# A change to a kernel

A Trainium2 kernel in Tile for eight cores. Each change is traced through the code before it is run; then its result is given, and at the end why.

## The inputs

From the reference program:

~~~python
kernel_name = 'mk_seq_postln_d1_jaxref_r4_80f470'
~~~

The reference program's inputs, by name, type and shape, before any split over the cores:

~~~text
L0_attn_x: bfloat16 [1, 4096, 256]
L0_attn_Wq: bfloat16 [256, 256]
L0_attn_Aq: bfloat16 [256, 8]
L0_attn_Bq: bfloat16 [8, 256]
L0_attn_Wk: bfloat16 [256, 256]
L0_attn_Ak: bfloat16 [256, 8]
L0_attn_Bk: bfloat16 [8, 256]
L0_attn_Wv: bfloat16 [256, 256]
L0_attn_Av: bfloat16 [256, 8]
L0_attn_Bv: bfloat16 [8, 256]
L0_attn_Wp: bfloat16 [256, 256]
L0_ffn_Wg: bfloat16 [256, 8]
L0_ffn_W1: bfloat16 [8, 256, 1024]
L0_ffn_b1: bfloat16 [8, 1024]
L0_ffn_W2: bfloat16 [8, 1024, 256]
L0_ffn_b2: bfloat16 [8, 256]
~~~

## The kernel

This version passes the check below. Lines that stand in the diff are not repeated here, as marked.

~~~python
import numpy as np
import ml_dtypes
import concourse.bass as bass
import concourse.tile as tile
from concourse import mybir
F32 = mybir.dt.float32
BF16 = mybir.dt.bfloat16
U32 = mybir.dt.uint32
# ... lines 9 to 48 stand in the diff
        cst = sb("cst")
        big = sb("big")
        xin = sb("xin", 2)
        wk = sb("wk", 2)
        ppool = sb("ppool", 4)
# ... lines 54 to 102 stand in the diff
            for e in range(0, 8, 2):
# ... lines 104 to 131 stand in the diff
                for ki in range(2):
                    nc.vector.tensor_copy(
                        wT[n][:, ki, :].rearrange("p (s g a d) -> p s g a d", s=2, g=2, a=4),
# ... lines 135 to 158 stand in the diff
                    nc.tensor.matmul(ps[:], lhsT=wT["q"][:, k, s * 128:(s + 1) * 128], rhs=xlT[:, k, :], start=(k == 0), stop=(k == 1))
                for q in range(4):
# ... lines 161 to 187 stand in the diff
                for kt in range(8 * qt):
                    for s in range(2):
                        for a in range(4):
                            if kt < WIN[8 * s + 2 * a + g]:
                                nd[g].append((s, kt, a))
            n = max(len(nd[0]), len(nd[1]))
            for i in range(0, n, 4):
                groups.append((None, [nd[0][i:i + 4], nd[1][i:i + 4]]))
            for s in range(2):
                for r in range(8):
                    kt = 8 * qt + r
# ... lines 199 to 255 stand in the diff
            mv = wk.tile([128, 2], F32, name="mv")
            nc.vector.bn_aggr(out=mv[:], in_=st[:])
            rs = wk.tile([128, 1], F32, name="rs")
            nc.vector.tensor_scalar(out=rs[:], in0=mv[:, 1:2], scalar1=1e-5, scalar2=None, op0=ALU.add)
            nc.gpsimd.tensor_tensor(out=rs[:], in0=rs[:], in1=eps[:], op=ALU.pow)
            nc.vector.tensor_scalar(out=dst, in0=src, scalar1=mv[:, 0:1], scalar2=rs[:], op0=ALU.subtract, op1=ALU.mult)
        srun = ctile([128, 4, 8], BF16, "srun")
        b1T = ctile([128, 64], F32, "b1T")
        st_qt = {}
        def post(qt, O):
            o0 = wk.tile([128, 272], F32, name="o0")
            nc.vector.tensor_copy(o0[:], O[0][:, 0:272])
            o1 = wk.tile([128, 16, 17], F32, name="o1")
            nc.vector.tensor_tensor(out=o1[:].rearrange("p h d -> p (h d)"), in0=o0[:], in1=O[1][:, 0:272], op=ALU.add)
            rl = wk.tile([128, 16], F32, name="rl")
# ... lines 271 to 292 stand in the diff
            lg = wk.tile([128, 8], F32, name="lg")
            nc.vector.tensor_copy(lg[:], ps[:, 0:8])
            v8 = wk.tile([128, 8], F32, name="v8")
            i8 = wk.tile([128, 8], U32, name="i8")
            nc.vector.max(out=v8[:], in_=lg[:])
            nc.vector.max_index(out=i8[:], in_max=v8[:], in_values=lg[:])
            i8f = wk.tile([128, 2], F32, name="i8f")
# ... lines 300 to 306 stand in the diff
            with tc.collective(replica_groups=GROUP, shared_outs=[allh[:]], sems=1) as cc:
                (recv,) = cc.sems
                cc.remote_dma_broadcast_einops(allh[:], ohs[:], remote_sem=recv, repeat="R p f -> S p R f")
                cc.wait_inc(recv, 16, acquire=[allh[:]])
            df = wk.tile([128, 1], F32, name="df")
            nc.vector.tensor_tensor(out=df[:], in0=v8[:, 1:2], in1=v8[:, 0:1], op=ALU.subtract)
            nc.gpsimd.tensor_tensor(out=df[:], in0=econ[:], in1=df[:], op=ALU.pow)
            gt = wk.tile([128, 2], F32, name="gt")
            nc.vector.tensor_scalar(out=gt[:, 0:1], in0=df[:], scalar1=1.0, scalar2=None, op0=ALU.add)
            nc.vector.reciprocal(gt[:, 0:1], gt[:, 0:1])
            nc.vector.tensor_tensor(out=gt[:, 1:2], in0=df[:], in1=gt[:, 0:1], op=ALU.mult)
            wf = wk.tile([128, 8], F32, name="wf")
            nc.vector.tensor_scalar(out=wf[:], in0=oh[:, 0, :], scalar1=gt[:, 0:1], scalar2=None, op0=ALU.mult)
            nc.vector.scalar_tensor_tensor(out=wf[:], in0=oh[:, 1, :], scalar=gt[:, 1:2], in1=wf[:], op0=ALU.mult, op1=ALU.add)
            sq = wk.tile([128, 8], BF16, name="sq")
            with nc.allow_low_precision(reason="counts up to 8 are exact"):
                nc.vector.tensor_reduce(out=sq[:], in_=allh[:].rearrange("p c e -> p e c"), op=ALU.add, axis=AX.X)
            if qt == 0:
                nc.vector.tensor_copy(srun[:, 0], sq[:])
# ... lines 326 to 334 stand in the diff
                nc.tensor.matmul(ps[:, 0:8], lhsT=ones_b, rhs=srun[:, qt - 1], start=False, stop=True)
# ... lines 336 to 349 stand in the diff
            for e in range(8):
                for cb in range(2):
                    ps = pM.tile([128, 512], F32, name="mm")
                    for c in range(4):
                        for k in range(2):
                            hc = (cb * 4 + c) * 128
# ... lines 356 to 368 stand in the diff
            with tc.collective(replica_groups=GROUP, shared_outs=[ob8[:]], sems=1) as cc:
                (recv,) = cc.sems
# ... lines 371 to 388 stand in the diff
~~~

## The check

Each version is built for the chip and then run in the instruction-level simulator with its race detector on. The run must end, and the outputs must be finite and agree with the reference within bounds. A version can fail by a data race, a semaphore race, a deadlock, NaN or inf, wrong values, a read of memory that it has not written, or a refusal by the build. The simulator fills memory that was never written with NaN and refuses most reads of bytes that still belong to an earlier tile. Tile gives a tile its slot at its first write; tiles of one tag take their slots in the order in which the code first writes them, while other ready work may be reordered; a deadlock over slots is found when the kernel is built. The race detector takes semaphore waits and drains, with what follows from them, as order. Queue order serves between TensorE's matmuls and transposes, except in the row-tile case below; on another engine it does not order a compute instruction's write after an earlier compute instruction's read, whatever the distance. It also counts as data races, when nothing orders them, two engines on one PSUM bank and 32-partition quadrant, reads included; two matmuls from different row tiles of one tiling mode into one bank and quadrant; and two Pool instructions in which different Q7 cores both read or both write the same 16 partitions, the cores being counted from each operand's start partition. A wait on an engine's compute instruction covers its earlier compute instructions. Most reads of SBUF or PSUM bytes last written under another tensor's name are refused, padding included.

## Change 1, to the kernel above

~~~diff
--- before.py
+++ after.py
@@ -9,40 +9,71 @@
 ALU = mybir.AluOpType
 ACT = mybir.ActivationFunctionType
 AX = mybir.AxisListType
+ENG = mybir.EngineType
 GROUP = [list(range(8))]
 T, D, H, E, HID = 4096, 256, 16, 8, 1024
 CAP = 1076.0
 SLOPES = [2.0 ** (-0.5 * (i + 1)) for i in range(H)]
-WIN = [min(32, int(np.ceil(100.0 / s / 128.0))) for s in SLOPES]
+WIN = [min(32, int(np.ceil(87.4 / s / 128.0))) for s in SLOPES]
 def input_shard_spec():
     return {}
+class Fill:
+    def __init__(self):
+        self.items, self.now = [], 0
+    def add(self, gen):
+        it = [gen, 0]
+        self.items.append(it)
+        return it
+    def step(self, budget):
+        self.now += 1
+        while budget > 0:
+            it = next((i for i in self.items if i[1] <= self.now), None)
+            if it is None:
+                return
+            budget -= self.pull(it)
+    def pull(self, it):
+        try:
+            r = next(it[0])
+        except StopIteration:
+            self.items.remove(it)
+            return 0
+        if r < 0:
+            it[1] = self.now - r
+            return 0
+        return r
+    def drain(self, it):
+        while it in self.items:
+            self.pull(it)
+    def drain_all(self):
+        while self.items:
+            self.drain(self.items[0])
 def kernel(tc, ins, outs):
     nc = tc.nc
     bf = ml_dtypes.bfloat16
     pid = nc.partition_id()
     x, out = ins["L0_attn_x"], outs[0]
-    ident_np = np.eye(128, dtype=np.float32)
-    c_ident = nc.inline_tensor(ident_np, name="c_ident")
     p = np.arange(128)[:, None]
     t16 = np.arange(16)[None, :]
-    mask_np = np.stack([(8 * t16 + c >= p) for c in range(8)]).astype(bf)
-    c_mask = nc.inline_tensor(np.ascontiguousarray(mask_np), name="c_mask")
+    mc_np = np.zeros((8, 128, 24), np.float32)
+    for c in range(8):
+        mc_np[c, :, :16] = (8 * t16 + c >= p)
+        mc_np[c, :, 16:16 + c] = 1.0
+    c_mc = nc.inline_tensor(mc_np.astype(bf), name="c_mc")
     j = (np.arange(32)[None, :] * 128 + np.arange(128)[:, None]).astype(np.float64)
     w_np = np.exp(-j[:, :, None] * np.array(SLOPES)[None, None, :])
     w_np = np.where(w_np < 1.2e-38, 0.0, w_np).astype(np.float32).reshape(128, 512)
+    cb_np = np.zeros((128, 128 + 264), np.float32)
+    cb_np[:, 0:128] = np.eye(128)
+    cb_np[:, 128:256] = (np.arange(128)[:, None] < np.arange(128)[None, :])
+    cb_np[:, 256:384] = 1.0
+    for a in range(4):
+        cb_np[:, 384 + a] = ((np.arange(128) % 64) // 16 == a)
+    c_b = nc.inline_tensor(cb_np.astype(bf), name="c_b")
     c_w = nc.inline_tensor(w_np.astype(bf), name="c_w")
-    misc_np = np.zeros((128, 128 + 128 + 8 + 8), np.float32)
-    misc_np[:, :128] = (np.arange(128)[:, None] < np.arange(128)[None, :])
-    misc_np[:, 128:256] = 1.0
-    for a in range(4):
-        misc_np[:, 256 + a] = ((np.arange(128) % 64) // 16 == a)
-    c_misc = nc.inline_tensor(misc_np.astype(bf), name="c_misc")
-    cless_np = np.zeros((8, 128, 8), np.float32)
-    for c in range(8):
-        cless_np[c, :, :c] = 1.0
-    c_cless = nc.inline_tensor(cless_np, name="c_cless")
-    iota_np = np.tile(np.arange(8, dtype=np.float32)[None], (128, 1))
-    c_iota = nc.inline_tensor(iota_np, name="c_iota")
+    cf_np = np.zeros((128, 136), np.float32)
+    cf_np[:, 0:128] = np.eye(128)
+    cf_np[:, 128:136] = np.arange(8)[None]
+    c_f = nc.inline_tensor(cf_np, name="c_f")
     from contextlib import ExitStack
     with ExitStack() as es:
         sb = lambda name, bufs=1: es.enter_context(tc.sbuf_pool(name=name, bufs=bufs))
@@ -54,49 +85,59 @@
         pS = es.enter_context(tc.psum_pool(name="pS", bufs=2))
         pO = es.enter_context(tc.psum_pool(name="pO", bufs=1))
         pM = es.enter_context(tc.psum_pool(name="pM", bufs=2))
+        es.enter_context(tc.manual_schedule(engines={ENG.PE, ENG.Activation}))
         def ctile(shape, dt, name):
             return cst.tile(shape, dt, name=name)
-        ident = ctile([128, 128], F32, "ident")
-        nc.sync.dma_start(out=ident[:], in_=c_ident[:, :])
+        cb = ctile([128, 392], BF16, "cb")
+        nc.sync.dma_start(out=cb[:], in_=c_b[:, :])
+        identb, ustrict, ones_b, bdm = cb[:, 0:128], cb[:, 128:256], cb[:, 256:384], cb[:, 384:388]
+        xl = ctile([128, 4, 256], BF16, "xl")
+        xq = x[0].rearrange("(q t c) d -> c t q d", t=128, c=8)
+        xv = x[0].rearrange("(m k p) d -> m p k d", p=128, k=8)
+        xp = [None] * 4
         wnat = {}
-        for i, n in enumerate("qkvp"):
+        for n in "qkvp":
             wnat[n] = ctile([128, 2, 256], BF16, "wn" + n)
-            (nc.sync, nc.scalar)[i % 2].dma_start(
-                out=wnat[n][:], in_=ins["L0_attn_W" + n][:, :].rearrange("(k p) i -> p k i", p=128))
         anat = ctile([128, 2, 3, 8], BF16, "anat")
         bnat = ctile([8, 3, 256], BF16, "bnat")
-        with nc.allow_non_contiguous_dma(reason="small lora factors"):
-            for i, n in enumerate("qkv"):
-                nc.scalar.dma_start(out=anat[:, :, i, :], in_=ins["L0_attn_A" + n][:, :].rearrange("(k p) r -> p k r", p=128))
-                nc.scalar.dma_start(out=bnat[:, i, :], in_=ins["L0_attn_B" + n][:, :])
-        xv = x[0].rearrange("(m k p) d -> m p k d", p=128, k=8)
-        xp = [None] * 4
-        def load_piece(m):
+        def load_w(eng, n):
+            eng.dma_start(out=wnat[n][:], in_=ins["L0_attn_W" + n][:, :].rearrange("(k p) i -> p k i", p=128))
+        def load_ab(eng, i):
+            with nc.allow_non_contiguous_dma(reason="small lora factors"):
+                eng.dma_start(out=anat[:, :, i, :], in_=ins["L0_attn_A" + "qkv"[i]][:, :].rearrange("(k p) r -> p k r", p=128))
+                eng.dma_start(out=bnat[:, i, :], in_=ins["L0_attn_B" + "qkv"[i]][:, :])
+        def load_piece(m, halves=1):
             xp[m] = xin.tile([128, 8, 256], BF16, name="xp")
-            nc.sync.dma_start(out=xp[m][:], in_=xv[m])
-        load_piece(0)
-        xl = ctile([128, 4, 256], BF16, "xl")
-        xq = x[0].rearrange("(q t c) d -> c t q d", t=128, c=8)
+            n = 8 // halves
+            for h in range(halves):
+                nc.sync.dma_start(out=xp[m][:, h * n:(h + 1) * n], in_=xv[m][:, h * n:(h + 1) * n])
+        load_ab(nc.scalar, 1)
+        load_w(nc.scalar, "k")
+        load_ab(nc.gpsimd, 0)
+        xp[0] = xin.tile([128, 8, 256], BF16, name="xp")
+        nc.sync.dma_start(out=xp[0][:, 0:4], in_=xv[0][:, 0:4])
+        load_w(nc.scalar, "q")
         nc.sync.dma_start(out=xl[:], in_=xq[bass.ds(pid, 1)].rearrange("o t q d -> (o t) q d"))
-        mask = ctile([128, 16], BF16, "mask")
-        nc.scalar.dma_start(out=mask[:], in_=c_mask[bass.ds(pid, 1)].rearrange("o p t -> (o p) t"))
+        load_ab(nc.gpsimd, 2)
+        load_w(nc.scalar, "v")
         wtab = ctile([128, 32, 16], BF16, "wtab")
         nc.scalar.dma_start(out=wtab[:], in_=c_w[:, :].rearrange("p (k h) -> p k h", h=16))
-        misc = ctile([128, 272], BF16, "misc")
-        nc.scalar.dma_start(out=misc[:], in_=c_misc[:, :])
-        ustrict, ones_b, bdm = misc[:, 0:128], misc[:, 128:256], misc[:, 256:260]
-        cless = ctile([128, 8], F32, "cless")
-        nc.scalar.dma_start(out=cless[:], in_=c_cless[bass.ds(pid, 1)].rearrange("o p t -> (o p) t"))
-        iota8 = ctile([128, 8], F32, "iota8")
-        nc.scalar.dma_start(out=iota8[:], in_=c_iota[:, :])
+        nc.sync.dma_start(out=xp[0][:, 4:8], in_=xv[0][:, 4:8])
+        mc = ctile([128, 24], BF16, "mc")
+        nc.gpsimd.dma_start(out=mc[:], in_=c_mc[bass.ds(pid, 1)].rearrange("o p t -> (o p) t"))
+        mask, cless = mc[:, 0:16], mc[:, 16:24]
+        load_w(nc.sync, "p")
         load_piece(1)
+        cf = ctile([128, 136], F32, "cf")
+        nc.sync.dma_start(out=cf[:], in_=c_f[:, :])
+        ident, iota8 = cf[:, 0:128], cf[:, 128:136]
         wg = ctile([128, 2, 8], BF16, "wg")
         b1n = ctile([64, 128], BF16, "b1n")
         b2n = ctile([8, 256], BF16, "b2n")
         with nc.allow_non_contiguous_dma(reason="small"):
-            nc.scalar.dma_start(out=wg[:], in_=ins["L0_ffn_Wg"][:, :].rearrange("(k p) e -> p k e", p=128))
-        nc.scalar.dma_start(out=b1n[:], in_=ins["L0_ffn_b1"][:, :].rearrange("e (c p) -> (e c) p", p=128))
-        nc.scalar.dma_start(out=b2n[:], in_=ins["L0_ffn_b2"][:, :])
+            nc.sync.dma_start(out=wg[:], in_=ins["L0_ffn_Wg"][:, :].rearrange("(k p) e -> p k e", p=128))
+        nc.sync.dma_start(out=b1n[:], in_=ins["L0_ffn_b1"][:, :].rearrange("e (c p) -> (e c) p", p=128))
+        nc.sync.dma_start(out=b2n[:], in_=ins["L0_ffn_b2"][:, :])
         w1 = big.tile([128, 8, 2, 1024], BF16, name="w1")
         w2 = big.tile([128, 8, 8, 256], BF16, name="w2")
         def load_ffn():
@@ -104,28 +145,31 @@
                 nc.sync.dma_start(out=w1[:, e:e + 2], in_=ins["L0_ffn_W1"][e:e + 2].rearrange("e (k p) h -> p e k h", p=128))
             for e in range(0, 8, 2):
                 nc.sync.dma_start(out=w2[:, e:e + 2], in_=ins["L0_ffn_W2"][e:e + 2].rearrange("e (c p) d -> p e c d", p=128))
-        identb = ctile([128, 128], BF16, "identb")
-        nc.vector.tensor_copy(identb[:], ident[:])
         wgf = ctile([128, 2, 8], F32, "wgf")
-        nc.vector.tensor_copy(wgf[:], wg[:])
         eps = ctile([128, 1], F32, "eps")
         nc.vector.memset(eps[:], -0.5)
         econ = ctile([128, 1], F32, "econ")
         nc.vector.memset(econ[:], float(np.e))
+        warm = ctile([128, 1], F32, "warm")
+        nc.scalar.activation(out=warm[:], in_=eps[:], func=ACT.Exp)
+        KT = [big.tile([128, 4096], BF16, name="KT%d" % s) for s in range(2)]
+        V = big.tile([128, 32, 16, 17], BF16, name="V")
+        Qbd = [big.tile([128, 4, 4, 128], BF16, name="Qbd%d" % s) for s in range(2)]
+        pdiag = [big.tile([128, 2, 4, 128], BF16, name="pd%d" % i) for i in range(8)]
         aT = ctile([8, 3, 256], BF16, "aT")
-        for i in range(3):
-            ps = pM.tile([128, 512], F32, name="mm")
-            for k in range(2):
-                nc.tensor.matmul(ps[0:8, k * 128:(k + 1) * 128], lhsT=anat[:, k, i, :], rhs=identb[:], start=True, stop=True)
+        wT = {n: ctile([128, 2, 256], BF16, "wT" + n) for n in "qkvp"}
+        def prep_a(i):
+            ps = pM.tile([128, 512], F32, name="mm")
+            for k in range(2):
+                nc.tensor.matmul(ps[0:8, k * 128:(k + 1) * 128], lhsT=anat[:, k, i, :], rhs=identb, start=True, stop=True)
             nc.vector.tensor_scalar(out=aT[:, i, :], in0=ps[0:8, 0:256], scalar1=2.0, scalar2=None, op0=ALU.mult)
-        wT = {}
-        for i, n in enumerate("qkvp"):
-            wT[n] = ctile([128, 2, 256], BF16, "wT" + n)
+        def prep_w(n):
+            i = "qkvp".index(n)
             ps = pM.tile([128, 512], F32, name="mm")
             for ki in range(2):
                 for ko in range(2):
                     o = ps[:, ki * 256 + ko * 128: ki * 256 + (ko + 1) * 128]
-                    nc.tensor.matmul(o, lhsT=wnat[n][:, ko, ki * 128:(ki + 1) * 128], rhs=identb[:], start=True, stop=(n == "p"), skip_group_check=True)
+                    nc.tensor.matmul(o, lhsT=wnat[n][:, ko, ki * 128:(ki + 1) * 128], rhs=identb, start=True, stop=(n == "p"), skip_group_check=True)
                     if n != "p":
                         nc.tensor.matmul(o, lhsT=bnat[:, i, ki * 128:(ki + 1) * 128], rhs=aT[:, i, ko * 128:(ko + 1) * 128], start=False, stop=True, skip_group_check=True)
             if n in "qk":
@@ -135,24 +179,18 @@
                         ps[:, ki * 256:(ki + 1) * 256].rearrange("p (s a g d) -> p s g a d", s=2, g=2, a=4))
             else:
                 nc.vector.tensor_copy(wT[n][:], ps[:].rearrange("p (k o) -> p k o", k=2))
-        KT = [big.tile([128, 4096], BF16, name="KT%d" % s) for s in range(2)]
-        V = big.tile([128, 32, 16, 17], BF16, name="V")
-        Qbd = [big.tile([128, 4, 4, 128], BF16, name="Qbd%d" % s) for s in range(2)]
-        pdiag = [big.tile([128, 2, 4, 128], BF16, name="pd%d" % i) for i in range(8)]
-        for i in range(8):
-            nc.gpsimd.memset(pdiag[i][:], 0.0)
-        nc.gpsimd.tensor_copy(V[:, :, :, 16], wtab[:])
-        def transposes(dst, srcs):
-            for n0 in range(0, len(srcs), 4):
-                for k in range(2):
-                    ps = pM.tile([128, 512], BF16, name="mm")
-                    nn = min(4, len(srcs) - n0)
-                    for n in range(nn):
-                        nc.tensor.transpose(ps[:, n * 128:(n + 1) * 128], srcs[n0 + n][:, k * 128:(k + 1) * 128], identb[:])
-                    nc.vector.tensor_copy(dst[:, k, n0 * 128:(n0 + nn) * 128], ps[:, 0:nn * 128])
+        def tr4(dst, srcs):
+            nn = len(srcs)
+            for k in range(2):
+                ps = pM.tile([128, 512], BF16, name="mm")
+                for n in range(nn):
+                    nc.tensor.transpose(ps[:, n * 128:(n + 1) * 128], srcs[n][:, k * 128:(k + 1) * 128], identb)
+                nc.vector.tensor_copy(dst[:, k, 0:nn * 128], ps[:, 0:nn * 128])
+                yield 270
         def do_q():
             xlT = big.tile([128, 2, 512], BF16, name="xlT")
-            transposes(xlT, [xl[:, q, :] for q in range(4)])
+            yield from tr4(xlT, [xl[:, q, :] for q in range(4)])
+            prep_w("q")
             for s in range(2):
                 ps = pM.tile([128, 512], F32, name="mm")
                 for k in range(2):
@@ -161,27 +199,34 @@
                     nc.vector.tensor_tensor(
                         out=Qbd[s][:, q], in0=ps[:, q * 128:(q + 1) * 128].unsqueeze(1).to_broadcast([128, 4, 128]),
                         in1=bdm.unsqueeze(2).to_broadcast([128, 4, 128]), op=ALU.mult)
-        def project(m):
-            xT = big.tile([128, 2, 1024], BF16, name="xT")
-            transposes(xT, [xp[m][:, k, :] for k in range(8)])
-            for nb in range(2):
-                for s in range(2):
-                    ps = pM.tile([128, 512], F32, name="mm")
+                yield 530
+        def project(m, nb, mid=None):
+            xT = big.tile([128, 2, 512], BF16, name="xT%d" % nb)
+            yield from tr4(xT, [xp[m][:, nb * 4 + k, :] for k in range(4)])
+            if mid:
+                mid()
+            for s in range(2):
+                ps = pM.tile([128, 512], F32, name="mm")
+                for k in range(2):
+                    nc.tensor.matmul(ps[:], lhsT=wT["k"][:, k, s * 128:(s + 1) * 128], rhs=xT[:, k, :], start=(k == 0), stop=(k == 1))
+                nc.vector.tensor_copy(KT[s][:, m * 1024 + nb * 512: m * 1024 + (nb + 1) * 512], ps[:])
+                kdone[2 * m + nb] = kdone.get(2 * m + nb, 0) + 1
+                yield 530
+            for kk in range(0, 4, 2):
+                ps = pM.tile([128, 512], F32, name="mm")
+                for z in range(2):
                     for k in range(2):
-                        nc.tensor.matmul(ps[:], lhsT=wT["k"][:, k, s * 128:(s + 1) * 128], rhs=xT[:, k, nb * 512:(nb + 1) * 512], start=(k == 0), stop=(k == 1))
-                    nc.vector.tensor_copy(KT[s][:, m * 1024 + nb * 512: m * 1024 + (nb + 1) * 512], ps[:])
-                for kk in range(nb * 4, nb * 4 + 4, 2):
-                    ps = pM.tile([128, 512], F32, name="mm")
-                    for z in range(2):
-                        for k in range(2):
-                            nc.tensor.matmul(ps[:, z * 256:(z + 1) * 256], lhsT=xT[:, k, (kk + z) * 128:(kk + z + 1) * 128], rhs=wT["v"][:, k, :], start=(k == 0), stop=(k == 1))
-                    kt = m * 8 + kk
-                    for z in range(2):
-                        nc.vector.tensor_tensor(
-                            out=V[:, kt + z, :, 0:16], in0=ps[:, z * 256:(z + 1) * 256].rearrange("p (h d) -> p h d", h=16),
-                            in1=wtab[:, kt + z, :].unsqueeze(2).to_broadcast([128, 16, 16]), op=ALU.mult)
-        def attention(qt):
-            O = [pO.tile([128, 512], F32, name="O%d" % u) for u in range(2)]
+                        nc.tensor.matmul(ps[:, z * 256:(z + 1) * 256], lhsT=xT[:, k, (kk + z) * 128:(kk + z + 1) * 128], rhs=wT["v"][:, k, :], start=(k == 0), stop=(k == 1))
+                kt = m * 8 + nb * 4 + kk
+                for z in range(2):
+                    nc.vector.tensor_tensor(
+                        out=V[:, kt + z, :, 0:16], in0=ps[:, z * 256:(z + 1) * 256].rearrange("p (h d) -> p h d", h=16),
+                        in1=wtab[:, kt + z, :].unsqueeze(2).to_broadcast([128, 16, 16]), op=ALU.mult)
+                yield 530
+        fill = Fill()
+        proj = {}
+        kdone = {}
+        def attention_groups(qt):
             groups = []
             nd = [[], []]
             for g in range(2):
@@ -199,57 +244,69 @@
                     a0 = [a for a in range(4) if kt < WIN[8 * s + 2 * a + 1]]
                     if a0:
                         groups.append((r, [[(s, kt, a) for a in a0], [(s, kt, a) for a in a0]]))
-            started = [False, False]
             total = sum(len(b) for _, bl in groups for b in bl)
-            done = 0
-            def av(r, bl, P):
-                nonlocal done
+            st = {"started": [False, False], "done": 0, "total": total, "O": None, "qt": qt}
+            return [(st, r, bl, i == len(groups) - 1) for i, (r, bl) in enumerate(groups)]
+        def do_qk(st, r, bl, last):
+            qt = st["qt"]
+            for b in bl:
+                for (s, kt, a) in b:
+                    f = proj.get(kt // 4)
+                    while f is not None and f in fill.items and kdone.get(kt // 4, 0) < 2:
+                        fill.pull(f)
+            S = pS.tile([128, 2, 512], F32, name="S")
+            wd = 128 if r is None else 128 - 16 * r
+            c0 = 128 - wd
+            i = [0, 0]
+            while i[0] < len(bl[0]) or i[1] < len(bl[1]):
                 for g in range(2):
-                    for i, (s, kt, a) in enumerate(bl[g]):
-                        h = 8 * s + 2 * a + g
-                        done += 1
-                        for u in range(2):
-                            nc.tensor.matmul(O[u][:, h * 17:(h + 1) * 17], lhsT=P[64 * u:64 * u + 64, g, i, :], rhs=V[64 * u:64 * u + 64, kt, h, :],
-                                             start=not started[u], stop=(done == total), skip_group_check=True)
-                            started[u] = True
-            pend = None
-            di = 0
-            for r, bl in groups:
-                S = pS.tile([128, 2, 512], F32, name="S")
-                wd = 128 if r is None else 128 - 16 * r
-                c0 = 128 - wd
+                    if i[g] >= len(bl[g]):
+                        continue
+                    s, kt, a = bl[g][i[g]]
+                    e = i[g] + 1
+                    while e < len(bl[g]) and bl[g][e][:2] == (s, kt) and bl[g][e][2] == bl[g][e - 1][2] + 1:
+                        e += 1
+                    nc.tensor.matmul(S[:, g, i[g] * wd:e * wd].rearrange("p (n w) -> p n w", w=wd),
+                                     lhsT=KT[s][64 * g:64 * g + 64, kt * 128:(kt + 1) * 128],
+                                     rhs=Qbd[s][64 * g:64 * g + 64, qt, a:a + e - i[g], c0:128], start=True, stop=True, skip_group_check=True)
+                    i[g] = e
+            return S
+        def do_exp(S, st, r, bl, last):
+            wd = 128 if r is None else 128 - 16 * r
+            c0 = 128 - wd
+            if r is None:
+                P = ppool.tile([128, 2, 4, 128], BF16, name="P")
+            else:
+                P = pdiag[r]
+            lens = [len(b) for b in bl]
+            if lens[0] == lens[1]:
+                nb = lens[0]
+                nc.scalar.activation(out=P[:, :, 0:nb, c0:128], in_=S[:, :, 0:nb * wd].rearrange("p g (n w) -> p g n w", w=wd), func=ACT.Exp, scale=0.25)
+            else:
                 for g in range(2):
-                    i = 0
-                    while i < len(bl[g]):
-                        s, kt, a = bl[g][i]
-                        e = i + 1
-                        while e < len(bl[g]) and bl[g][e][:2] == (s, kt) and bl[g][e][2] == bl[g][e - 1][2] + 1:
-                            e += 1
-                        nc.tensor.matmul(S[:, g, i * wd:e * wd].rearrange("p (n w) -> p n w", w=wd),
-                                         lhsT=KT[s][64 * g:64 * g + 64, kt * 128:(kt + 1) * 128],
-                                         rhs=Qbd[s][64 * g:64 * g + 64, qt, a:a + e - i, c0:128], start=True, stop=True, skip_group_check=True)
-                        i = e
-                if r is None:
-                    P = ppool.tile([128, 2, 4, 128], BF16, name="P")
-                else:
-                    P = pdiag[r]
-                lens = [len(b) for b in bl]
-                if lens[0] == lens[1]:
-                    nb = lens[0]
-                    nc.scalar.activation(out=P[:, :, 0:nb, c0:128], in_=S[:, :, 0:nb * wd].rearrange("p g (n w) -> p g n w", w=wd), func=ACT.Exp, scale=0.25)
-                else:
-                    for g in range(2):
-                        if lens[g]:
-                            nc.scalar.activation(out=P[:, g, 0:lens[g], c0:128], in_=S[:, g, 0:lens[g] * wd].rearrange("p (n w) -> p n w", w=wd), func=ACT.Exp, scale=0.25)
-                if r is not None:
-                    nb = lens[0]
-                    dg = P[:, :, 0:nb, c0:c0 + 16]
-                    nc.gpsimd.tensor_tensor(out=dg, in0=dg, in1=mask[:].unsqueeze(1).unsqueeze(1).to_broadcast([128, 2, nb, 16]), op=ALU.mult)
-                if pend is not None:
-                    av(*pend)
-                pend = (r, bl, P)
-            av(*pend)
-            return O
+                    if lens[g]:
+                        nc.scalar.activation(out=P[:, g, 0:lens[g], c0:128], in_=S[:, g, 0:lens[g] * wd].rearrange("p (n w) -> p n w", w=wd), func=ACT.Exp, scale=0.25)
+            if r is not None:
+                nb = lens[0]
+                dg = P[:, :, 0:nb, c0:c0 + 16]
+                nc.gpsimd.tensor_tensor(out=dg, in0=dg, in1=mask.unsqueeze(1).unsqueeze(1).to_broadcast([128, 2, nb, 16]), op=ALU.mult)
+            return P
+        def do_av(P, st, r, bl, last):
+            for b in bl:
+                for (s, kt, a) in b:
+                    f = proj.get(kt // 4)
+                    if f is not None and f in fill.items:
+                        fill.drain(f)
+            if st["O"] is None:
+                st["O"] = [pO.tile([128, 512], F32, name="O%d" % u) for u in range(2)]
+            for g in range(2):
+                for i, (s, kt, a) in enumerate(bl[g]):
+                    h = 8 * s + 2 * a + g
+                    st["done"] += 1
+                    for u in range(2):
+                        nc.tensor.matmul(st["O"][u][:, h * 17:(h + 1) * 17], lhsT=P[64 * u:64 * u + 64, g, i, :], rhs=V[64 * u:64 * u + 64, kt, h, :],
+                                         start=not st["started"][u], stop=(st["done"] == st["total"]), skip_group_check=True)
+                        st["started"][u] = True
         def layernorm(src, dst):
             st = wk.tile([128, 6], F32, name="st")
             nc.vector.bn_stats(out=st[:], in_=src)
@@ -271,22 +328,28 @@
             nc.vector.reciprocal(rl[:], o1[:, :, 16])
             on = wk.tile([128, 16, 16], BF16, name="on")
             nc.vector.tensor_tensor(out=on[:], in0=o1[:, :, 0:16], in1=rl[:].unsqueeze(2).to_broadcast([128, 16, 16]), op=ALU.mult)
+            yield -3
             oT = wk.tile([128, 2, 128], BF16, name="oT")
-            transposes(oT, [on[:].rearrange("p h d -> p (h d)")])
+            yield from tr4(oT, [on[:].rearrange("p h d -> p (h d)")])
+            yield -1
             ps = pM.tile([128, 512], F32, name="mm")
             for k in range(2):
                 nc.tensor.matmul(ps[:, 0:256], lhsT=oT[:, k, :], rhs=wT["p"][:, k, :], start=(k == 0), stop=(k == 1))
+            yield 270
             r1 = wk.tile([128, 256], F32, name="r1")
             nc.vector.tensor_tensor(out=r1[:], in0=ps[:, 0:256], in1=xl[:, qt, :], op=ALU.add)
             x1 = wk.tile([128, 256], F32, name="x1")
             layernorm(r1[:], x1[:])
-            ps = pM.tile([128, 512], F32, name="mm")
-            for k in range(2):
-                nc.tensor.transpose(ps[:, k * 128:(k + 1) * 128], x1[:, k * 128:(k + 1) * 128], ident[:])
+            yield -5
+            ps = pM.tile([128, 512], F32, name="mm")
+            for k in range(2):
+                nc.tensor.transpose(ps[:, k * 128:(k + 1) * 128], x1[:, k * 128:(k + 1) * 128], ident)
             x1Tf = wk.tile([128, 2, 128], F32, name="x1Tf")
             x1T = wk.tile([128, 2, 128], BF16, name="x1T")
             nc.vector.tensor_copy(x1Tf[:], ps[:, 0:256].rearrange("p (k t) -> p k t", k=2))
             nc.vector.tensor_copy(x1T[:], x1Tf[:])
+            yield 600
+            yield -2
             ps = pM.tile([128, 512], F32, name="mm")
             for k in range(2):
                 nc.tensor.matmul(ps[:, 0:8], lhsT=x1Tf[:, k, :], rhs=wgf[:, k, :], start=(k == 0), stop=(k == 1))
@@ -300,7 +363,7 @@
             nc.vector.tensor_copy(i8f[:], i8[:, 0:2])
             oh = wk.tile([128, 2, 8], F32, name="oh")
             for k in range(2):
-                nc.vector.tensor_scalar(out=oh[:, k, :], in0=iota8[:], scalar1=i8f[:, k:k + 1], scalar2=None, op0=ALU.is_equal)
+                nc.vector.tensor_scalar(out=oh[:, k, :], in0=iota8, scalar1=i8f[:, k:k + 1], scalar2=None, op0=ALU.is_equal)
             ohs = wk.tile([128, 8], BF16, name="ohs")
             nc.vector.tensor_tensor(out=ohs[:], in0=oh[:, 0, :], in1=oh[:, 1, :], op=ALU.add)
             allh = wk.tile([128, 8, 8], BF16, name="allh")
@@ -326,9 +389,11 @@
             elif qt < 3:
                 nc.vector.tensor_tensor(out=srun[:, qt], in0=srun[:, qt - 1], in1=sq[:], op=ALU.add)
             cm = wk.tile([128, 8, 8], F32, name="cm")
-            nc.vector.tensor_tensor(out=cm[:], in0=allh[:], in1=cless[:].unsqueeze(2).to_broadcast([128, 8, 8]), op=ALU.mult)
+            nc.vector.tensor_tensor(out=cm[:], in0=allh[:], in1=cless.unsqueeze(2).to_broadcast([128, 8, 8]), op=ALU.mult)
             own = wk.tile([128, 8], F32, name="own")
             nc.vector.tensor_reduce(out=own[:], in_=cm[:].rearrange("p c e -> p e c"), op=ALU.add, axis=AX.X)
+            yield 200
+            yield -9
             ps = pM.tile([128, 512], F32, name="mm")
             nc.tensor.matmul(ps[:, 0:8], lhsT=ustrict, rhs=sq[:], start=True, stop=(qt == 0))
             if qt:
@@ -336,14 +401,18 @@
             nc.vector.tensor_tensor(out=own[:], in0=ps[:, 0:8], in1=own[:], op=ALU.add)
             nc.vector.scalar_tensor_tensor(out=wf[:], in0=own[:], scalar=CAP, in1=wf[:], op0=ALU.is_lt, op1=ALU.mult)
             st_qt[qt] = (x1, x1T, wf)
+            yield 60
+            yield -2
         def moe(qt):
             x1, x1T, wf = st_qt[qt]
             ps = pM.tile([128, 512], F32, name="mm")
-            nc.tensor.transpose(ps[0:8, 0:128], wf[:], ident[:])
+            nc.tensor.transpose(ps[0:8, 0:128], wf[:], ident)
+            yield 100
             wfT = wk.tile([8, 128], BF16, name="wfT")
             nc.vector.tensor_copy(wfT[:], ps[0:8, 0:128])
             ps = pM.tile([128, 512], F32, name="mm")
             nc.tensor.matmul(ps[:, 0:256], lhsT=wfT[:], rhs=b2n[:], start=True, stop=True)
+            yield 140
             acc = wk.tile([128, 256], F32, name="acc")
             nc.vector.tensor_tensor(out=acc[:], in0=ps[:, 0:256], in1=x1[:], op=ALU.add)
             hp = big.tile([128, 8, 8, 128], BF16, name="hp")
@@ -356,13 +425,17 @@
                             nc.tensor.matmul(ps[:, c * 128:(c + 1) * 128], lhsT=w1[:, e, k, hc:hc + 128], rhs=x1T[:, k, :], start=(k == 0), stop=(k == 1))
                     nc.vector.tensor_tensor(out=hp[:, e, cb * 4:cb * 4 + 4, :], in0=ps[:].rearrange("p (c t) -> p c t", c=4),
                                             in1=b1T[:, e * 8 + cb * 4: e * 8 + cb * 4 + 4].unsqueeze(2).to_broadcast([128, 4, 128]), op=ALU.add)
+                    yield 540
+            yield -2
             for e in range(0, 8, 2):
                 nc.scalar.activation(out=hp[:, e:e + 2], in_=hp[:, e:e + 2], func=ACT.Gelu_apprx_tanh)
+            yield -3
             for e in range(8):
                 ps = pM.tile([128, 512], F32, name="mm")
                 for c in range(8):
                     nc.tensor.matmul(ps[:, 0:256], lhsT=hp[:, e, c, :], rhs=w2[:, e, c, :], start=(c == 0), stop=(c == 7))
                 nc.vector.scalar_tensor_tensor(out=acc[:], in0=ps[:, 0:256], scalar=wf[:, e:e + 1], in1=acc[:], op0=ALU.mult, op1=ALU.add)
+                yield 1050
             ob = wk.tile([128, 256], BF16, name="ob")
             layernorm(acc[:], ob[:])
             ob8 = wk.tile([128, 8, 256], BF16, name="ob8")
@@ -371,18 +444,54 @@
                 cc.remote_dma_broadcast_einops(ob8[:], ob[:], remote_sem=recv, repeat="R p f -> S p R f")
                 cc.wait_inc(recv, 16, acquire=[ob8[:]])
             nc.sync.dma_start(out=out[0].rearrange("(q t c) d -> q t c d", t=128, c=8)[qt], in_=ob8[:])
-        do_q()
-        project(0)
+        p0 = project(0, 0)
+        prep_a(1)
+        next(p0), next(p0)
+        prep_w("k")
+        prep_a(0)
+        next(p0), next(p0)
+        for _ in do_q():
+            pass
+        prep_a(2)
+        prep_w("v")
+        proj[0] = fill.add(p0)
+        for i in range(8):
+            nc.gpsimd.memset(pdiag[i][:], 0.0)
+        nc.gpsimd.tensor_copy(V[:, :, :, 16], wtab[:])
+        proj[1] = fill.add(project(0, 1))
+        def late_prep():
+            nc.vector.tensor_copy(wgf[:], wg[:])
+            prep_w("p")
+            ps = pM.tile([128, 512], F32, name="mm")
+            nc.tensor.matmul(ps[:, 0:64], lhsT=b1n[:], rhs=cb[0:64, 0:64], start=True, stop=True)
+            nc.vector.tensor_copy(b1T[:], ps[:, 0:64])
+            yield 600
         load_piece(2)
         load_ffn()
-        ps = pM.tile([128, 512], F32, name="mm")
-        nc.tensor.matmul(ps[:, 0:64], lhsT=b1n[:], rhs=identb[0:64, 0:64], start=True, stop=True)
-        nc.vector.tensor_copy(b1T[:], ps[:, 0:64])
-        for qt in range(4):
-            O = attention(qt)
-            if qt < 3:
-                project(qt + 1)
-                if qt == 0:
+        fill.add(late_prep())
+        def chain(*gens):
+            for g in gens:
+                yield from g
+        for nb in range(2):
+            proj[2 + nb] = fill.add(project(1, nb))
+        def boundary(st):
+            qt = st["qt"]
+            if qt + 2 < 4:
+                if qt + 2 == 3:
                     load_piece(3)
-            post(qt, O)
-            moe(qt)
+                for nb in range(2):
+                    proj[2 * (qt + 2) + nb] = fill.add(project(qt + 2, nb))
+            fill.add(chain(post(qt, st["O"]), moe(qt)))
+        G = [g for qt in range(4) for g in attention_groups(qt)]
+        S = {}
+        for i in range(2):
+            S[i] = do_qk(*G[i])
+        for i in range(len(G)):
+            P = do_exp(S.pop(i), *G[i])
+            if i + 2 < len(G):
+                S[i + 2] = do_qk(*G[i + 2])
+            do_av(P, *G[i])
+            if G[i][3]:
+                boundary(G[i][0])
+            fill.step(400)
+        fill.drain_all()
~~~

### Trace

1. Hunks in order.
 - Constants: `WIN` uses 87.4 instead of 100. The constants are packed into `c_mc` (24 columns), `c_b` (392) and `c_f` (136). A `Fill` class is added.
 - Setup: `tc.manual_schedule` for PE and Activation. Tiles `cb`, `mc`, `cf` replace seven tiles. Loads move between the sync, scalar and gpsimd queues, and `xp[0]` is loaded in halves.
 - Prep: `prep_a`, `prep_w`, `warm`, and `tr4` as a generator.
 - `project(m, nb)`: `xT` is split into `xT0` and `xT1`, with a `kdone` count.
 - Attention: split into `do_qk`, `do_exp`, `do_av`, run over one list `G`. Tags `S` (2), `P` (4), `O0`/`O1` (1).
 - `post` and `moe` become generators with sleeps.
 - Driver: `boundary`, `fill.step(400)`, `drain_all`.

2. `WIN`. Does the shorter window drop a key that counts? The table zeroes weights below 1.2e-38, and ln(1.2e-38) is about -87.32. A dropped tile starts at j*slope >= 87.4, so every weight in it was already 0, in `V` and in the denominator column alike. WIN becomes 1, 2, 2, 3, 4, 6, 8, 11, 16, 22, 31, 32 and so on. Every head keeps kt = 0, so every column group of O is written. Closed.

3. Packed constants. In `cb`, 0:128 is the identity, 128:256 strict upper, 256:384 ones, 384:388 the block mask. 128+264 = 392 matches the tile. `mc` 0:16 is the mask and 16:24 is `cless`, where 0 and 1 are exact in bf16. `cf` 0:128 is the fp32 identity and 128:136 the iota. Each is written by one DMA under its own name before any reader. In `late_prep`, `cb[0:64, 0:64]` is the closure's tile, because the loop variable `cb` in `moe` is local to `moe`. The old tiles come to 1408 bytes of payload and the new ones to about 1380, so space hardly moves.

4. Loads. The gpsimd DMAs move matching dtypes without transposing; the Trainium skill's DMA page ties only transpose to SP/ACT, so Pool may issue these. `bnat` and `anat` get indices 1, 0 and 2, so all three are written. The two halves of `xp[0]` cover 0:4 and 4:8; `project(0,0)` reads the first half and `project(0,1)` the second.

5. Prep order: `prep_a(1)`, two pulls of `p0` (transposes), `prep_w("k")`, `prep_a(0)`, two pulls (K, so `kdone[0]` = 2), `do_q` (which calls `prep_w("q")`), `prep_a(2)`, `prep_w("v")`. Each `aT[:, i]` precedes its `prep_w`, and `wT["v"]` precedes the V pulls. `wT["p"]`, `wgf` and `b1T` come from `late_prep`; step 8 dates them.

6. `load_piece(2)` is traced before `project(0, 1)` has read `xp[0]`, and `xin` has 2 slots. Can the DMA overwrite the tile or lock up? The slot goes to `xp[2]` at its first write, after the release of `xp[0]`, which depends on all accessors, later-traced ones included. Those readers are PE transposes needing only the second half's DMA and `identb`. Nothing ahead of them on PE needs `xp[2]`, first read by `project(2, .)`. SP is not in the manual set. No cycle.

7. Group counts. qt 0: 16 diagonal. qt 1: lists of 47 and 51, so 13 groups, plus 3+8 diagonal = 24. qt 2: 79 and 86, so 22+8 = 30. qt 3: 103 and 116, so 29+8 = 37. The total is 107, with boundaries at i = 15, 39, 69, 106. An uneven group such as 0 against 3 takes the per-g branch and skips the empty side. Diagonal groups always rewrite the same `c0:128` of `pdiag[r]`, and the memset keeps columns below c0 zero.

8. `Fill`, by hand. `do_av(G[0])` drains `p0`. Steps 1-4 run proj1, and `do_av(G[4])` finishes it. Step 5 runs `late_prep`, 6-10 proj2, 11-15 proj3, 16-20 proj4, 21-25 proj5. Step 26 starts chain 0, which reads O of qt 0. Lookahead reaches only registered projections: qt 2 diagonals need proj4/5 (boundary 0), qt 3 diagonals need proj6/7 (boundary 1). `do_qk` pulls until `kdone` is 2 and `do_av` drains before reading V. `xT0` users follow one another in order.

9. O has one slot per tag, yet `do_av(G[16])` at i = 16 writes the new O before step 26 traces `nc.vector.tensor_copy(o0[:], O[0][:, 0:272])`. With PE in fixed order, is that a deadlock? The new first write waits for the release by `o0` and `o1`. These run on VectorE, which is not manual, and need only matmuls already ahead on PE. No earlier tile with a later PE reader holds their `wk` slots. So VectorE can run them while PE waits. The same holds for qt 1 (read traced at step 66, new write at i = 40). For qt 2 the read is traced at step 70, before the write at i = 70.

10. Can three chains hold a two-slot `wk` tag, or two hold the single `hp`? Chain 0: 29 transposes, 31 projection, 36, 39 routing and collective, 48, then `moe` from 50, `hp` filled through 65, Gelu at 68, w2 products 71-78, end at 79. Chain 1 starts at 66: transposes at 69, projection at 79, routing at 87, `moe` from 98. Chain 2 starts at 70: transposes at 79-80, x1 at 81, routing at 89, then sleep to 98. By 81, chain 0's `x1` and `x1T` have no later reader, and its last `wf` read is at 78, before chain 2's `wf` at 89. `hp` of chain 1 is first written at 98, after its last read at 78. Chain 1 holds the budget from 98 to 107, then `drain_all` finishes chains 1, 2 and 3 in list order. Never more than two holders, and `srun` is updated in the order 0, 1, 2.

11. `mm` has two slots. A `ps` is held across `yield 270`, `yield 100` and `yield 140`; each time budget remains, so the same chain resumes at once. Even otherwise its reader is a VectorE instruction dependent only on earlier PE work. `S`: `do_qk(G[i+2])` follows `do_exp(G[i])`, which frees its slot. ACT order is exp, then Gelu on data from earlier PE work: no inversion.

12. PSUM: 4 banks for S, 2 for O, 2 for mm, total 8. S bank g takes only row tile g; O[u] takes only row tile u. The first matmul into each O tile starts the bank once (`started`); later heads use disjoint columns with start off, one of the Trainium skill's two idioms for groups sharing a bank (PSUM page). Matmuls now interleaved go to other banks.

13. Collectives: no yield lies inside a `with tc.collective`, and all cores trace the same order, chain 0's ob8 at 79, chain 1's allh at 87, chain 2's at 89. `allh` of chain 2 takes chain 0's slot, whose readers were traced by 39. Each send precedes its own wait.

14. No fault stands. The riskiest access is the new O written ahead of the traced read of the old one, closed by `o0` and `o1` sitting on VectorE outside `engines={ENG.PE, ENG.Activation}`. What remains is a slot cycle in the build not visible here. The forecast is a pass.

Verdict before the run: it passes the check (chance of passing: 82 in 100).

### Result

The version passed the check.

## Why change 1 passed

A near version read memory that it had not written, or went out of bounds:

~~~text
concourse.bass_interp.WorkerFailure: Worker process crashed during simulation: 1 (exit code 1), 2 (exit code 1), 3 (exit code 1), 4 (exit code 1), 5 (exit code 1), 6 (exit code 1), 7 (exit code 1), 8 (exit code 1)
Worker 1 raised RuntimeError: Attempt to read data for sbuf tensor wTv_189 (id: 44) accessed memory that's uninitialized
(The other workers' errors are in this exception's `raised`, and on stderr.)
~~~

From that version to this one:

~~~diff
--- before.py
+++ after.py
@@ -211,4 +211,5 @@
                     nc.tensor.matmul(ps[:], lhsT=wT["k"][:, k, s * 128:(s + 1) * 128], rhs=xT[:, k, :], start=(k == 0), stop=(k == 1))
                 nc.vector.tensor_copy(KT[s][:, m * 1024 + nb * 512: m * 1024 + (nb + 1) * 512], ps[:])
+                kdone[2 * m + nb] = kdone.get(2 * m + nb, 0) + 1
                 yield 530
             for kk in range(0, 4, 2):
@@ -225,4 +226,5 @@
         fill = Fill()
         proj = {}
+        kdone = {}
         def attention_groups(qt):
             groups = []
@@ -251,6 +253,6 @@
                 for (s, kt, a) in b:
                     f = proj.get(kt // 4)
-                    if f is not None and f in fill.items:
-                        fill.drain(f)
+                    while f is not None and f in fill.items and kdone.get(kt // 4, 0) < 2:
+                        fill.pull(f)
             S = pS.tile([128, 2, 512], F32, name="S")
             wd = 128 if r is None else 128 - 16 * r
@@ -291,4 +293,9 @@
             return P
         def do_av(P, st, r, bl, last):
+            for b in bl:
+                for (s, kt, a) in b:
+                    f = proj.get(kt // 4)
+                    if f is not None and f in fill.items:
+                        fill.drain(f)
             if st["O"] is None:
                 st["O"] = [pO.tile([128, 512], F32, name="O%d" % u) for u in range(2)]
@@ -438,13 +445,15 @@
                 cc.wait_inc(recv, 16, acquire=[ob8[:]])
             nc.sync.dma_start(out=out[0].rearrange("(q t c) d -> q t c d", t=128, c=8)[qt], in_=ob8[:])
+        p0 = project(0, 0)
         prep_a(1)
+        next(p0), next(p0)
         prep_w("k")
         prep_a(0)
-        for _ in project(0, 0, lambda: None):
+        next(p0), next(p0)
+        for _ in do_q():
             pass
         prep_a(2)
         prep_w("v")
-        for _ in do_q():
-            pass
+        proj[0] = fill.add(p0)
         for i in range(8):
             nc.gpsimd.memset(pdiag[i][:], 0.0)
~~~

The place most likely to break is the first use of `wT["v"]`, because `prep_w` now runs for one weight at a time, between pulls of `project(0, 0)`. In the original kernel a loop over "qkvp" filled all four `wT` tiles before `project(0)`.

The near version ran `for _ in project(0, 0, lambda: None):` to its end, V matmuls with `rhs=wT["v"][:, k, :]` included, and only then `prep_w("v")`. Its message names `wTv_189` as uninitialized SBUF. Tile orders a read after the writes traced before it; a write traced later cannot feed it.

Here `p0` is pulled only four times before that: `next(p0), next(p0)` twice covers the two rounds of four transposes and the two K blocks. Its V part runs after `prep_w("v")`: `proj[0] = fill.add(p0)`, then `fill.drain(f)` in `do_av` before group 0 reads V. `do_qk` needs only K; its `kdone` test, already 2 for block 0, does not pull `p0` further, so the first scores can be issued before the V part.

The deciding rule comes from the message and the check: no read of memory not yet written.

On a chip. No chip run of this version is shown, and a pass in the simulator leaves that open.

The trace in hindsight. The forecast was right. Step 5 decided it: four pulls of `p0` stop short of V, and "`wT["v"]` precedes the V pulls"; step 8 adds that `do_av(G[0])` drains `p0`. One statement is false. Step 1: "replace seven tiles"; six go: `ident`, `identb`, `mask`, `misc`, `cless`, `iota8`, whose payloads make step 3's 1408 bytes. Recounted, the 107 groups, the boundaries 15, 39, 69 and 106, and the chain steps hold. Steps 6 and 9 rested on a guess that engines outside the `manual_schedule` set may be reordered; the pass settles that no slot cycle forms. Step 14 ranks the early O write as riskiest, while the run on record broke at `wTv`.

To carry over. When a projection becomes a generator pulled in pieces around its weight preparation, count the yields and check that each weight tile is written in traced order before the pull that reads it.
